# Expert MLP rework: the first product comes out already transposed, with each tile's first-layer weights staged into a double-buffered static copy by ScalarE and VectorE

A Trainium2 kernel in raw Bass, reviewed for correctness before it was run.

## The reference

~~~python
import numpy as np
import jax
import jax.numpy as jnp
def _softmax(x, axis=-1):
    return jax.nn.softmax(x, axis=axis)
def _gelu(x):
    return jax.nn.gelu(x, approximate=True)
def _silu(x):
    return jax.nn.silu(x)
def _sigmoid(x):
    return jax.nn.sigmoid(x)
def _layernorm(x, axis=-1, eps=1e-05):
    m = jnp.mean(x, axis=axis, keepdims=True)
    v = jnp.var(x, axis=axis, keepdims=True)
    return (x - m) / jnp.sqrt(v + eps)
def _scatter_add(tgt, idx, src, axis=0):
    return tgt.at[idx].add(src)
def _segment_sum(src, seg, n):
    return jax.ops.segment_sum(src, seg, n)
kernel_name = 'mk_audio_tower_d1_tok_audfeat768_r4_5dee88'
def setup_inputs(seed: int=0):
    np.random.seed(seed)
    _w = jnp.asarray
    def _rec_inputs():
        import jax
        import jax.numpy as jnp
        _rk = jax.random.key(seed)
        x = -0.000253961 + 1 * jax.random.normal(jax.random.fold_in(_rk, 1), (64, 90, 250), jnp.float32)
        return x
    x = _rec_inputs()
    def _L0_tok_setup():
        import jax, jax.numpy as jnp
        import numpy as np
        CHANNELS = 90
        PATCH = 16
        EMBED = 192
        key = jax.random.key(seed)
        k_x, k_w, k_b = jax.random.split(key, 3)
        in_feat = CHANNELS * PATCH
        x = jax.random.normal(k_x, (128, CHANNELS, 512), dtype=jnp.float32)
        bound = 1.0 / np.sqrt(in_feat)
        W = jax.random.uniform(k_w, (EMBED, in_feat), dtype=jnp.float32, minval=-bound, maxval=bound)
        b = jax.random.uniform(k_b, (EMBED,), dtype=jnp.float32, minval=-bound, maxval=bound)
        return {'x': x, 'W': W, 'b': b}
    _L0_tok_all = _L0_tok_setup()
    _L0_tok_in = {k: v for k, v in _L0_tok_all.items() if k in ('W', 'b')}
    del _L0_tok_all
    def _L0_attn_setup():
        import math
        import jax, jax.numpy as jnp
        import numpy as np
        B, N, D_IN, D_OUT = (8, 512, 192, 192)
        key = jax.random.key(seed)
        k1, k2, k3 = jax.random.split(key, 3)
        x = jax.random.normal(k1, (B, N, D_IN), dtype=jnp.float32)
        W_qkv = jax.random.normal(k2, (D_IN, 3 * D_OUT), dtype=jnp.float32) * (1.0 / math.sqrt(D_IN))
        b_qkv = jax.random.normal(k3, (3 * D_OUT,), dtype=jnp.float32) * 0.02
        return {'x': x, 'W_qkv': W_qkv, 'b_qkv': b_qkv}
    _L0_attn_all = _L0_attn_setup()
    _L0_attn_in = {k: v for k, v in _L0_attn_all.items() if k in ('W_qkv', 'b_qkv')}
    del _L0_attn_all
    def _L0_ffn_setup():
        import jax, jax.numpy as jnp
        import numpy as np
        E = 16
        K = 4
        H = 192
        I = 384
        LIMIT = 7.0
        ALPHA = 1.702
        EPS = 1e-05
        def rmsnorm(x, scale):
            xf = x.astype(jnp.float32)
            inv = jax.lax.rsqrt(jnp.mean(xf * xf, axis=-1, keepdims=True) + EPS)
            return (xf * inv).astype(x.dtype) * scale
        def swiglu(x, limit=LIMIT, alpha=ALPHA):
            x_glu = x[..., ::2]
            x_lin = x[..., 1::2]
            x_glu = jnp.minimum(x_glu, limit)
            x_lin = jnp.clip(x_lin, -limit, limit)
            return x_glu * jax.nn.sigmoid(alpha * x_glu) * (x_lin + 1.0)
        key = jax.random.key(seed)
        ks = jax.random.split(key, 7)
        s = 0.02
        return {'x': jax.random.normal(ks[0], (2, 256, H), dtype=jnp.float32), 'norm_scale': jnp.ones((H,), dtype=jnp.float32), 'gate_w': jax.random.normal(ks[1], (E, H), dtype=jnp.float32) * s, 'gate_b': jnp.zeros((E,), dtype=jnp.float32), 'mlp1_w': jax.random.normal(ks[2], (E, 2 * I, H), dtype=jnp.float32) * s, 'mlp1_b': jax.random.normal(ks[3], (E, 2 * I), dtype=jnp.float32) * s, 'mlp2_w': jax.random.normal(ks[4], (E, H, I), dtype=jnp.float32) * s, 'mlp2_b': jax.random.normal(ks[5], (E, H), dtype=jnp.float32) * s}
    _L0_ffn_all = _L0_ffn_setup()
    _L0_ffn_in = {k: v for k, v in _L0_ffn_all.items() if k in ('norm_scale', 'gate_w', 'gate_b', 'mlp1_w', 'mlp1_b', 'mlp2_w', 'mlp2_b')}
    del _L0_ffn_all
    return {'x': x, 'L0_tok_W': _L0_tok_in['W'], 'L0_tok_b': _L0_tok_in['b'], 'L0_attn_W_qkv': _L0_attn_in['W_qkv'], 'L0_attn_b_qkv': _L0_attn_in['b_qkv'], 'L0_ffn_norm_scale': _L0_ffn_in['norm_scale'], 'L0_ffn_gate_w': _L0_ffn_in['gate_w'], 'L0_ffn_gate_b': _L0_ffn_in['gate_b'], 'L0_ffn_mlp1_w': _L0_ffn_in['mlp1_w'], 'L0_ffn_mlp1_b': _L0_ffn_in['mlp1_b'], 'L0_ffn_mlp2_w': _L0_ffn_in['mlp2_w'], 'L0_ffn_mlp2_b': _L0_ffn_in['mlp2_b']}
def reference(x, L0_tok_W, L0_tok_b, L0_attn_W_qkv, L0_attn_b_qkv, L0_ffn_norm_scale, L0_ffn_gate_w, L0_ffn_gate_b, L0_ffn_mlp1_w, L0_ffn_mlp1_b, L0_ffn_mlp2_w, L0_ffn_mlp2_b):
    import jax
    import jax.numpy as jnp
    def _L0_tok_ref(x, W, b):
        import jax, jax.numpy as jnp
        import numpy as np
        CHANNELS = 90
        PATCH = 16
        EMBED = 192
        B, C, T = x.shape
        n = T // PATCH
        patches = x[:, :, :n * PATCH].reshape(B, C, n, PATCH)
        patches = patches.transpose(0, 2, 1, 3).reshape(B, n, C * PATCH)
        return jnp.einsum('bnf,ef->bne', patches, W) + b
    def _L0_attn_ref(x, W_qkv, b_qkv):
        import math
        import jax, jax.numpy as jnp
        import numpy as np
        B, N, D_IN, D_OUT = (8, 512, 192, 192)
        d_out = D_OUT
        qkv = jnp.einsum('bnd,de->bne', x, W_qkv) + b_qkv
        q = qkv[:, :, :d_out]
        k = qkv[:, :, d_out:2 * d_out]
        v = qkv[:, :, 2 * d_out:3 * d_out]
        scale = 1.0 / math.sqrt(d_out)
        scores = jnp.einsum('bqd,bkd->bqk', q, k) * scale
        attn = jax.nn.softmax(scores, axis=-1)
        context = jnp.einsum('bqk,bkd->bqd', attn, v)
        return context
    def _L0_ffn_ref(x, norm_scale, gate_w, gate_b, mlp1_w, mlp1_b, mlp2_w, mlp2_b):
        import jax, jax.numpy as jnp
        import numpy as np
        E = 16
        K = 4
        H = 192
        I = 384
        LIMIT = 7.0
        ALPHA = 1.702
        EPS = 1e-05
        def rmsnorm(x, scale):
            xf = x.astype(jnp.float32)
            inv = jax.lax.rsqrt(jnp.mean(xf * xf, axis=-1, keepdims=True) + EPS)
            return (xf * inv).astype(x.dtype) * scale
        def swiglu(x, limit=LIMIT, alpha=ALPHA):
            x_glu = x[..., ::2]
            x_lin = x[..., 1::2]
            x_glu = jnp.minimum(x_glu, limit)
            x_lin = jnp.clip(x_lin, -limit, limit)
            return x_glu * jax.nn.sigmoid(alpha * x_glu) * (x_lin + 1.0)
        B, T, _ = x.shape
        t = rmsnorm(x, norm_scale)
        g = jnp.einsum('bth,eh->bte', t, gate_w) + gate_b
        top_vals, top_idx = jax.lax.top_k(g, K)
        route_w = jax.nn.softmax(top_vals, axis=-1)
        t_flat = t.reshape(B * T, H)
        idx_flat = top_idx.reshape(B * T, K)
        w_flat = route_w.reshape(B * T, K)
        onehot = jax.nn.one_hot(idx_flat, E, dtype=t_flat.dtype)
        comb = jnp.einsum('nke,nk->ne', onehot, w_flat)
        h = jnp.einsum('nh,ech->nec', t_flat, mlp1_w) + mlp1_b
        a = swiglu(h)
        y = jnp.einsum('nec,ehc->neh', a, mlp2_w) + mlp2_b
        out_flat = jnp.einsum('neh,ne->nh', y, comb)
        return x + out_flat.reshape(B, T, H)
    h = _L0_tok_ref(x, L0_tok_W, L0_tok_b)
    h = h + _L0_attn_ref(_layernorm(h, axis=-1), L0_attn_W_qkv, L0_attn_b_qkv)
    h = h + _L0_ffn_ref(_layernorm(h, axis=-1), L0_ffn_norm_scale, L0_ffn_gate_w, L0_ffn_gate_b, L0_ffn_mlp1_w, L0_ffn_mlp1_b, L0_ffn_mlp2_w, L0_ffn_mlp2_b)
    return h
_drawn_inputs = setup_inputs
def setup_inputs(seed=0):
    import zlib
    import numpy as np
    out = dict(_drawn_inputs(seed))
    spreads = {'L0_ffn_norm_scale': (1.0, 0.6), 'L0_ffn_gate_b': (0.0, 0.71)}
    factors = {'L0_ffn_gate_w': 3.405,
     'L0_ffn_mlp1_w': 3.057,
     'L0_ffn_mlp1_b': 8.0,
     'L0_ffn_mlp2_w': 2.977,
     'L0_ffn_mlp2_b': 8.0}
    for name, (base, spread) in spreads.items():
        noise = np.random.default_rng([zlib.crc32(name.encode()), seed]).standard_normal(out[name].shape)
        drawn = base * np.exp(spread * noise) if base else spread * noise
        out[name] = jnp.asarray(drawn.astype(out[name].dtype))
    for name, factor in factors.items():
        out[name] = (out[name] * factor).astype(out[name].dtype)
    return out
~~~

## The kernel before

This version passed the check below.

Parts that the change does not touch are left out, as marked.

~~~python
from contextlib import ExitStack
import concourse.bass as bass
from concourse import mybir
F32 = mybir.dt.float32
F16 = mybir.dt.float16
I32 = mybir.dt.int32
U32 = mybir.dt.uint32
ALU = mybir.AluOpType
ACT = mybir.ActivationFunctionType
AX = mybir.AxisListType
CLIPS, CHANNELS, PATCH, SEQ = 64, 90, 16, 15
TOKENS = CLIPS * SEQ
TILES = 8
TT = TOKENS // TILES
FEAT = CHANNELS * PATCH
FC = 12
FK = FEAT // FC
H = 192
HC = 2
HK = H // HC
E, K, I = 16, 4, 384
IC = I // 128
SLOTS = 128
SLOT_BITS = 7
MT = TOKENS * K // SLOTS + E - 1
PAIRS = TILES * K
AHEAD = 2
EPS = 1e-5
LIMIT, ALPHA = 7.0, 1.702
SCALE = 1.0 / float(H) ** 0.5
OFF_CLIP = -1.0e30
ROW = H + E
W1E = HC * 2 * I
W2E = IC * H
RING = 3
GATHERS = 4
GROUP = 4
SETTLED = 12
FIRST = (0, 2, 6, FC)
EARLY = TILES - 2
POOL_EVERY = 3
def audio_tower_kernel(nc, x, tok_w, tok_b, qkv_w, qk_b, v_b, norm_scale, gate_w, gate_b,
                       w1, b1, w2, b2, out):
    ctx = ExitStack()
    with ctx:
        def sb(name, shape, dt=F32):
            return ctx.enter_context(nc.sbuf_tensor(name, shape, dt))
        def sem(name):
            return ctx.enter_context(nc.semaphore(name))
        t_rows = nc.dram_tensor("t_rows", (TOKENS, ROW), F32).ap()
        w1_sb = sb("w1_sb", [128, E * W1E])
        w2_sb = sb("w2_sb", [128, E * W2E])
        tokw = sb("tokw", [128, FC * H])
        tokw_sb = tokw[0:FK, :].rearrange("p (c n) -> p c n", c=FC)
        qkvw = sb("qkvw", [128, HC * (3 * H + 2)])
        qkvw_sb = qkvw[0:HK, :].rearrange("p (c n) -> p c n", c=HC)
# ... lines 57 to 62 left out
        gateb_sb = sb("gateb_sb", [TT, E])
        ident = sb("ident", [128, 128])
        clip_mask = sb("clip_mask", [TT, TT])
        before = sb("before", [TT, SLOTS], F16)
        ones = sb("ones", [TT, SLOTS], F16)
        iota_e = sb("iota_e", [TT, E])
        iota_s = sb("iota_s", [TT, SLOTS], F16)
        token_id = sb("token_id", [TT, TILES])
        pad_row = sb("pad_row", [SLOTS, 2])
        lower = sb("lower", [E, TILES, E], F16)
        eps_sb = sb("eps_sb", [TT, 1])
        minus_half = sb("minus_half", [TT, 1])
        uc = sb("uc", [TT, 2, H])
        x_sb = sb("x_sb", [FK, RING * FC * TT])
        h = sb("h", [TT, TILES, H])
        hn_all = sb("hn_all", [128, TILES * H])
# ... lines 79 to 107 left out
        topif = sb("topif", [TT, TILES, K])
        nh = TILES * K * E
        hot = tokw[0:TT, 0:nh].rearrange("p (i k e) -> p i k e", i=TILES, k=K)
        prod = tokw[0:TT, nh:2 * nh].rearrange("p (i k e) -> p i k e", i=TILES, k=K)
        hot3 = tokw[0:TT, 0:nh].rearrange("p (c e) -> p c e", e=E)
        prod3 = tokw[0:TT, nh:2 * nh].rearrange("p (c e) -> p c e", e=E)
        mask = sb("mask", [TT, TILES, E], F16)
        dv = sb("dv", [TT, TILES, K])
        ev = sb("ev", [TT, TILES, K])
        es = sb("es", [TT, TILES])
        route = sb("route", [TT, TILES, K])
        comb = sb("comb", [TT, TILES, E])
        comb_prod = qkvw[0:TT, 0:K * TILES * E].rearrange("p (k i e) -> p k i e", k=K, i=TILES)
        combT = sb("combT", [E, TILES, TT])
        cnt_i = tokw[0:E, 2 * nh:2 * nh + 2 * TT].bitcast(I32).rearrange("p (a t) -> p a t", a=2)
        cnt_t = sb("cnt_t", [E, TT], F16)
        cnt_c = sb("cnt_c", [E, 1])
        upto = sb("upto", [E, E], F16)
        iota_c = sb("iota_c", [E, MT])
        ended = sb("ended", [E, MT], F16)
        o = K * TILES * E
        pos_i = qkvw[0:TT, o:o + 3 * PAIRS].bitcast(I32).rearrange("p (a c) -> p a c", a=3)
        pos_lo = qkvw[0:TT, o + 3 * PAIRS:o + 4 * PAIRS]
        pos_hi = qkvw[0:TT, o + 4 * PAIRS:o + 5 * PAIRS].bitcast(F16)[:, 0:PAIRS]
        owner = sb("owner", [1, -(-MT // GROUP) * GROUP], I32)
        pad_now = sb("pad_now", [SLOTS, MT])
        get_row = sb("get_row", [SLOTS, MT], U32)
        put_row = sb("put_row", [SLOTS, MT], U32)
        xg = [hn_all[:, c * ROW:(c + 1) * ROW] for c in range(GATHERS)]
        ysb = [hn_all[:, GATHERS * ROW + c * H:GATHERS * ROW + (c + 1) * H] for c in range(RING)]
        weight = sb("weight", [SLOTS, GATHERS])
        xT = sb("xT", [HK + 1, 2, HC, SLOTS])
        glu, lin, sig, gs = (ln2_all[:, n * I:(n + 1) * I] for n in range(4))
        act_a = tokw[:, 2 * nh:2 * nh + I]
        aT = tokw[:, 2 * nh + I:2 * nh + 2 * I].rearrange("p (c t) -> p c t", c=IC)
        x_ring = x_sb[:, :].rearrange("p (r c t) -> p r c t", r=RING, c=FC)
        half = x_sb[:, :].bitcast(F16)
        nl = PAIRS * SLOTS
        nr = PAIRS * MT
        lo_hot = half[:, 0:nl].rearrange("p (c s) -> p c s", c=PAIRS)
        hi_val = half[:, nl:nl + 2 * nr].rearrange("p (c v m) -> p c v m", c=PAIRS, v=2)
        o = (nl + 2 * nr) // 2
        landed = x_sb[0:1, o:o + 2 * MT].bitcast(I32).rearrange("p (b m) -> p b m", b=2)
        before_it = x_sb[0:1, o + 2 * MT:o + 2 * (2 * MT + RING)].bitcast(I32).rearrange("p (b m) -> p b m", b=2)
        o += 2 * (2 * MT + RING)
        owned = x_sb[0:1, o:o + MT].bitcast(I32)
        bank = [ctx.enter_context(nc.psum_tensor(f"bank{n}", [128, 512], F32)) for n in range(8)]
        ps_emb = [bank[int(i == 1)][0:TT, 0:H] for i in range(TILES)]
        ps_hT = bank[2][0:HK, 0:HC * TT].rearrange("p (c t) -> p c t", c=HC)
        o = HC * (H + 1)
        ps_fold = bank[3][0:HK, 0:o].rearrange("p (c n) -> p c n", c=HC)
        ps_fold_k = bank[3][0:HK, o:o + HC]
        ps_fold_1 = bank[3][0:TT, o + HC:o + HC + 1]
        ps_key = bank[3][0:HK, 0:HC * TT].rearrange("p (c t) -> p c t", c=HC)
        ps_v = bank[4][0:TT, 0:H + 1]
        ps_s = bank[5][0:TT, 0:TT]
        ps_pT = bank[6][0:TT, 0:TT]
        ps_o = bank[7][0:TT, 0:H]
        late = [bank[int(i < TILES - 1)] for i in range(TILES)]
        ps_tT = [late[i][0:HK, 0:HC * TT].rearrange("p (c t) -> p c t", c=HC) for i in range(TILES)]
        ps_gate = [late[i][0:TT, HC * TT:HC * TT + E] for i in range(TILES)]
        ps_end = bank[7][0:E, 0:1]
        ps_owner = bank[7][0:1, 1:1 + MT]
        ps_rank = bank[4][0:TT, 0:TILES * E]
        ps_cnt = bank[5][0:E, 0:TT]
        ps_rows = bank[6][0:SLOTS, 0:2 * MT]
        ps_cT = [bank[n][0:E, 0:4 * TT].rearrange("p (c t) -> p c t", c=4) for n in (0, 1)]
        ps_b2 = [bank[n][0:TT, 0:2 * H].rearrange("p (c t) -> p c t", c=2) for n in (3, 2, 4, 5)]
        ps_glu = bank[0][:, 0:I]
        ps_lin = bank[1][:, 0:I]
        ps_aT = bank[2][:, 0:IC * SLOTS].rearrange("p (c t) -> p c t", c=IC)
        ps_xT = bank[3][0:HK, 0:HC * SLOTS].rearrange("p (c t) -> p c t", c=HC)
        ps_y = bank[4][:, 0:H]
        s_x = [sem(f"s_x{c}") for c in range(RING)]
        s_first = [sem(f"s_first{n}") for n in range(len(FIRST) - 1)]
        s_small = sem("s_small")
        s_qkvw = sem("s_qkvw")
        s_b1 = sem("s_b1")
        s_w = [sem(f"s_w{e}") for e in range(E)]
        s_ready = sem("s_ready")
        N_SMALL = 6
        s_tokb = sem("s_tokb")
        s_pool = sem("s_pool")
        s_const = sem("s_const")
        s_iotas = sem("s_iotas")
        s_emb = sem("s_emb")
        s_h = sem("s_h")
        s_stat = sem("s_stat")
        s_rstd = sem("s_rstd")
        s_hn = sem("s_hn")
        s_hT = sem("s_hT")
        s_hTc = sem("s_hTc")
        s_fold = sem("s_fold")
        s_foldc = sem("s_foldc")
        s_mask_c = sem("s_mask_c")
        s_key = sem("s_key")
        s_v = sem("s_v")
        s_keyc = sem("s_keyc")
        s_vc = sem("s_vc")
        s_s = sem("s_s")
        s_sm = sem("s_sm")
        s_nmax = sem("s_nmax")
        s_prob = sem("s_prob")
        s_pT = sem("s_pT")
# ... lines 212 to 237 left out
        s_cTc = sem("s_cTc")
        s_b2 = sem("s_b2")
        s_b2c = sem("s_b2c")
        s_cntc = sem("s_cntc")
        s_cnt = sem("s_cnt")
        s_end = sem("s_end")
        s_ended = sem("s_ended")
        s_own = sem("s_own")
        s_owner = sem("s_owner")
        s_apart = sem("s_apart")
        s_free = sem("s_free")
        s_uses = sem("s_uses")
        s_pos = sem("s_pos")
        s_hi = sem("s_hi")
        s_hi_val = sem("s_hi_val")
        s_hot = sem("s_hot")
        s_hot_pool = sem("s_hot_pool")
        s_rows = sem("s_rows")
        s_table = sem("s_table")
        s_base = sem("s_base")
        s_got = [sem(f"s_got{c}") for c in range(GATHERS)]
        s_put = [sem(f"s_put{c}") for c in range(RING)]
        s_base_out = sem("s_base_out")
        s_weight = sem("s_weight")
        s_xT = sem("s_xT")
        s_xTc = sem("s_xTc")
        s_glu = sem("s_glu")
        s_gluc = sem("s_gluc")
        s_sig = sem("s_sig")
        s_lin = sem("s_lin")
        s_linc = sem("s_linc")
        s_gs = sem("s_gs")
        s_a = sem("s_a")
        s_aT = sem("s_aT")
        s_aTc = sem("s_aTc")
        s_y = sem("s_y")
        s_yc = sem("s_yc")
        def owners(engine, g):
            n = min(GROUP, MT - GROUP * g)
            _, found = nc.values_load_multi_w_load_instructions(
                owner[0:1, GROUP * g:GROUP * g + n], engines=[engine], min_val=0, max_val=E - 1,
                skip_runtime_bounds_check_because="owner is a count of 0 or more, held to E - 1")
            return found
        block = ctx.enter_context(nc.Block())
        @block.sync
        def _(sp):
            for n in range(len(FIRST) - 1):
                c = slice(FIRST[n], FIRST[n + 1])
                sp.dma_start(tokw_sb[:, c, :], tok_w[:, c, :]).then_inc(s_first[n], 16)
                sp.dma_start(x_ring[:, 0, c], x[0][:, c, :]).then_inc(s_first[n], 16)
            def load_expert(e):
                sp.dma_start(w1_sb[0:HK, e * W1E:(e + 1) * W1E], w1[e]).then_inc(s_w[e], 16)
                sp.dma_start(w2_sb[:, e * W2E:(e + 1) * W2E], w2[e]).then_inc(s_w[e], 16)
            for i in range(1, TILES):
                if i >= RING:
                    sp.wait_ge(s_emb, i - RING + 1)
                sp.dma_start(x_ring[:, i % RING], x[i]).then_inc(s_x[i % RING], 16)
                if i == 1:
                    sp.dma_start(tokb_sb[:, :], tok_b.broadcast_to([TT, H])).then_inc(s_tokb, 16)
                if i == RING - 1:
                    sp.dma_start(vb_sb[:, :], v_b.broadcast_to([TT, H])).then_inc(s_small, 16)
                    sp.dma_start(nscale_sb[:, :], norm_scale.broadcast_to([TT, H])).then_inc(s_small, 16)
                    sp.dma_start(gateb_sb[:, :], gate_b.broadcast_to([TT, E])).then_inc(s_small, 16)
                    sp.dma_start(qkb_sb[:, :], qk_b).then_inc(s_small, 16)
                    sp.dma_start(gatew_sb[:, :, :], gate_w).then_inc(s_small, 16)
                    sp.dma_start(b2_sb[:, :], b2).then_inc(s_small, 16)
                    sp.dma_start(qkvw_sb[:, :, 0:3 * H + 1], qkv_w).then_inc(s_qkvw, 16)
                    sp.dma_start(w1_sb[HK:HK + 1, :].rearrange("p (e c n) -> p e c n", e=E, c=HC)[:, :, HC - 1, :],
                                 b1).then_inc(s_b1, 16)
                if i >= RING:
# ... lines 308 to 310 left out
            for e in range(E):
                sp.wait_ge(s_w[e], 32)
                sp.sem_inc(s_ready, 1)
            sp.wait_ge(s_base_out, 32)
            for c in range(RING):
                sp.wait_ge(s_put[c], 16 * len(range(c, MT, RING)))
        @block.gpsimd
        def _(pool):
# ... lines 319 to 326 left out
            link(g.memset(minus_half[:, :], -0.5))
            link(g.memset(ident[:, :], 0.0))
            g.affine_select(out=ident[:, :], in_=ident[:, :], compare_op=ALU.not_equal, fill=1.0, base=0,
                            pattern=[[-1, 128]], channel_multiplier=1).then_inc(s_const, 1)
            link(g.memset(clip_mask[:, :], 0.0))
# ... lines 332 to 338 left out
            g.affine_select(out=before[:, :], in_=before[:, :], compare_op=ALU.is_ge, fill=0.0, base=-1,
                            pattern=[[1, SLOTS]], channel_multiplier=-1).then_inc(s_const, 1)
            link(g.memset(lower[:, :, :], float(SLOTS)))
            g.affine_select(out=lower[:, :, :], in_=lower[:, :, :], compare_op=ALU.is_ge, fill=0.0, base=-1,
                            pattern=[[0, TILES], [1, E]], channel_multiplier=-1).then_inc(s_const, 1)
# ... lines 344 to 346 left out
            pool.wait_ge(s_const, 6)
            g.memset(xT[HK:HK + 1, :, :, :], 1.0).then_inc(s_const, 1)
            pool.wait_ge(s_const, 7)
            g.iota(int_sb[:, 0, :], pattern=[[1, 160]], base=0, channel_multiplier=0).then_inc(s_iotas, 1)
# ... lines 351 to 397 left out
            def gather(m, slot):
                g.indirect_dma_start(out=xg[slot], out_offset=None, in_=t_rows,
                                     in_offset=bass.IndirectOffsetOnAxis(ap=get_row[:, m:m + 1], axis=0),
                                     ).then_inc(s_got[slot], 16)
            def scatter(m):
# ... lines 403 to 407 left out
                for back, uses in held:
                    pool.wait_ge(s_put[(m - back) % RING], uses)
                    pool.sem_inc(s_free, 1)
                pool.wait_ge(s_yc, m + 1)
                g.indirect_dma_start(out=out,
                                     out_offset=bass.IndirectOffsetOnAxis(ap=put_row[:, m:m + 1], axis=0),
                                     in_=ysb[m % RING], in_offset=None, compute_op=ALU.add,
                                     ).then_inc(s_put[m % RING], 16)
# ... lines 416 to 436 left out
        def _(act):
            a = nc.scalar
            def copy_hT(i):
                act.wait_ge(s_hT, i + 1)
                if i >= 2:
                    act.wait_ge(s_v, i - 1)
                    act.wait_ge(s_s, i - 1)
                a.copy(hT[:, i % 2], ps_hT).then_inc(s_hTc, 1)
            def softmax(i):
                act.wait_ge(s_nmax, i + 1)
# ... lines 447 to 450 left out
            def copy_pT(i):
                act.wait_ge(s_pT, i + 1)
                if i >= 1:
                    act.wait_ge(s_o, i)
                a.copy(probT[:, :], ps_pT).then_inc(s_pTc, 1)
            def copy_v(i):
                act.wait_ge(s_v, i + 1)
                if i >= 2:
                    act.wait_ge(s_o, i - 1)
                a.copy(v[:, i % 2, :], ps_v).then_inc(s_vc, 1)
            def copy_tT(i):
                act.wait_ge(s_tT, i + 1)
                if i >= 2:
                    act.wait_ge(s_gate, i - 1)
                a.copy(tT[:, i % 2], ps_tT[i]).then_inc(s_tTc, 1)
            def store_t(i):
                act.wait_ge(s_t, i + 1)
                act.dma_start(t_rows[i * TT:(i + 1) * TT, 0:H], hn[:, i, :]).then_inc(s_trow, 16)
            act.wait_ge(s_fold, 1)
            a.copy(fold[:, :, :], ps_fold[:, :, 0:H]).then_inc(s_foldc, 1)
            a.activation(fold_k[:, :], ps_fold_k, ACT.Copy, scale=SCALE).then_inc(s_foldc, 1)
            a.activation(fold_q, ps_fold[:, :, H], ACT.Copy, scale=SCALE).then_inc(s_foldc, 1)
# ... lines 473 to 476 left out
                    softmax(i - 1)
                    copy_pT(i - 1)
                if i >= 3:
                    copy_tT(i - 3)
                if i < TILES:
                    copy_v(i)
                if i + 1 < TILES:
                    copy_hT(i + 1)
                if i >= 3:
                    store_t(i - 3)
            act.wait_ge(s_dv, 1)
            a.activation(ev[:, :, :], dv[:, :, :], ACT.Exp).then_inc(s_ev, 1)
            act.wait_ge(s_w[0], 32)
            act.dma_start(out[TOKENS:TOKENS + SLOTS, :], w2_sb[:, 0:H]).then_inc(s_base_out, 16)
            act.wait_ge(s_comb, 1)
            act.dma_start(t_rows.rearrange("(i p) n -> p i n", p=TT)[:, :, H:ROW], comb[:, :, :]).then_inc(s_trow, 16)
            for n in range(2):
                act.wait_ge(s_cT, n + 1)
                a.copy(combT[:, 4 * n:4 * n + 4, :], ps_cT[n]).then_inc(s_cTc, 1)
            act.wait_ge(s_hi, 1)
            for i in range(TILES):
                c = slice(K * i, K * i + K)
                a.activation(hi_val[:, c, 0, :], hi_val[:, c, 1, :], ACT.Copy,
                             scale=token_id[:, i:i + 1]).then_inc(s_hi_val, 1)
            a.activation(sig[:, 0:1], pad_row[:, 0:1], ACT.Sigmoid)
            act.wait_ge(s_owner, 1)
            experts = []
            def copy_xT(j):
                act.wait_ge(s_xT, j + 1)
                if j >= 2:
                    act.wait_ge(s_lin, j - 1)
                a.copy(xT[0:HK, j % 2], ps_xT).then_inc(s_xTc, 1)
            def copy_weight(j):
                if j % GROUP == 0:
                    experts.extend(owners(mybir.EngineType.Activation, j // GROUP))
                if j >= GATHERS:
                    act.wait_ge(s_yc, j + 1 - GATHERS)
                slot = j % GATHERS
                a.copy(weight[:, slot:slot + 1], xg[slot][:, bass.ds(experts[j] + H, 1)]).then_inc(s_weight, 1)
            def copy_aT(j):
                act.wait_ge(s_aT, j + 1)
                if j >= 1:
                    act.wait_ge(s_y, j)
                a.copy(aT[:, :, :], ps_aT).then_inc(s_aTc, 1)
            def copy_y(j):
                act.wait_ge(s_y, j + 1)
                if j >= RING:
                    act.wait_ge(s_put[j % RING], 16 * (j // RING))
                act.wait_ge(s_weight, j + 1)
                slot = j % GATHERS
                a.activation(ysb[j % RING], ps_y, ACT.Copy, scale=weight[:, slot:slot + 1]).then_inc(s_yc, 1)
            copy_xT(0)
            copy_weight(0)
            act.wait_ge(s_b2c, 4)
            act.dma_start(out[0:TOKENS, :].rearrange("(i p) n -> p i n", p=TT), h[:, :, :]).then_inc(s_base_out, 16)
            for j in range(MT):
                if j >= 1:
                    copy_aT(j - 1)
                act.wait_ge(s_gluc, j + 1)
                if j >= 1:
                    act.wait_ge(s_gs, j)
                a.activation(sig, glu, ACT.Sigmoid, scale=ALPHA).then_inc(s_sig, 1)
                if j + 1 < MT:
                    copy_xT(j + 1)
                    copy_weight(j + 1)
                if j >= 1:
                    copy_y(j - 1)
            copy_aT(MT - 1)
            copy_y(MT - 1)
        @block.vector
        def _(dve):
            d = nc.vector
            n = 0
            def link(ins):
                nonlocal n
                n += 1
                ins.then_inc(s_dve, 1)
                dve.wait_ge(s_dve, n)
            dve.wait_ge(s_iotas, 3)
            d.tensor_copy(iota_e[:, :], int_sb[0:TT, 0, 0:E])
            d.tensor_copy(iota_s[:, :], int_sb[0:TT, 0, 0:SLOTS])
            d.tensor_copy(token_id[:, :], int_sb[0:TT, 1, 0:TILES])
            d.tensor_copy(iota_c[:, :], int_sb[0:E, 0, 0:MT])
            link(d.tensor_copy(pad_row[:, 0:1], int_sb[:, 2, 0:1]))
            d.tensor_scalar(pad_row[:, 1:2], pad_row[:, 0:1], -1.0, None, ALU.mult)
            dve.wait_ge(s_tokb, 16)
            def embed(i):
                dve.wait_ge(s_emb, i + 1)
                d.tensor_tensor(h[:, i, :], ps_emb[i], tokb_sb[:, :], ALU.add).then_inc(s_h, 1)
                dve.wait_ge(s_h, i + 1)
                link(d.bn_stats(bn[:, i, :], h[:, i, :]))
                d.bn_aggr(mv[:, i, :], bn[:, i, :]).then_inc(s_stat, 1)
            def normalise(i):
                dve.wait_ge(s_rstd, i + 1)
                d.tensor_scalar(hn[:, i, :], h[:, i, :], mv[:, i, 0:1], rstd[:, i:i + 1],
                                ALU.subtract, ALU.mult).then_inc(s_hn, 1)
            def scores(i):
                dve.wait_ge(s_s, i + 1)
                dve.wait_ge(s_vc, i + 1)
                if i >= 1:
                    dve.wait_ge(s_prob, i)
# ... lines 578 to 679 left out
            dve.wait_ge(s_cnt, 1)
            link(d.tensor_scalar(cnt_i[:, 0, :], ps_cnt, float(SLOTS - 1), None, ALU.add))
            link(d.tensor_scalar(cnt_i[:, 1, :], cnt_i[:, 0, :], SLOT_BITS, None, ALU.arith_shift_right))
            d.tensor_copy(cnt_t[:, :], cnt_i[:, 1, :]).then_inc(s_cntc, 1)
# ... lines 684 to 686 left out
            with nc.allow_low_precision("whole numbers"):
                link(d.tensor_reduce(pos_i[:, 0, :], prod3, AX.X, ALU.add))
            d.tensor_scalar(pos_i[:, 1, :], pos_i[:, 0, :], SLOTS - 1, None, ALU.bitwise_and)
            link(d.tensor_scalar(pos_i[:, 2, :], pos_i[:, 0, :], SLOT_BITS, None, ALU.arith_shift_right))
            d.tensor_copy(pos_lo, pos_i[:, 1, :]).then_inc(s_pos, 1)
# ... lines 692 to 697 left out
            d.tensor_scalar(ended[:, :], iota_c[:, :], cnt_c[:, 0:1], None, ALU.is_ge).then_inc(s_ended, 1)
            for c in [c for c in range(PAIRS) if c % POOL_EVERY < POOL_EVERY - 1]:
                d.tensor_scalar(lo_hot[:, c, :], iota_s[:, :], pos_lo[:, c:c + 1], None,
                                ALU.is_equal).then_inc(s_hot, 1)
            dve.wait_ge(s_own, 1)
            d.tensor_scalar(owner[:, 0:MT], ps_owner, float(E - 1), None, ALU.min).then_inc(s_owner, 1)
            d.tensor_copy(owned[:, :], ps_owner).then_inc(s_owner, 1)
            dve.wait_ge(s_rows, 1)
            d.tensor_copy(get_row[:, :], ps_rows[:, 0:MT]).then_inc(s_table, 1)
            link(d.tensor_scalar(pad_now[:, :], ps_rows[:, MT:2 * MT], pad_row[:, 1:2], pad_row[:, 0:1],
                                 ALU.mult, ALU.add))
            d.tensor_tensor(put_row[:, :], pad_now[:, :], ps_rows[:, 0:MT], ALU.add).then_inc(s_table, 1)
            dve.wait_ge(s_owner, 2)
            for back in (1, 2):
                d.tensor_tensor(landed[:, back - 1, back:MT], owned[:, back:MT], owned[:, 0:MT - back],
                                ALU.not_equal).then_inc(s_apart, 1)
            dve.wait_ge(s_apart, 2)
            for back in (1, 2):
                d.scalar_tensor_tensor(out=landed[:, back - 1, back:MT], in0=owned[:, back:MT],
                                       scalar=float(E), in1=landed[:, back - 1, back:MT],
                                       op0=ALU.is_ge, op1=ALU.max).then_inc(s_apart, 1)
            dve.wait_ge(s_apart, 4)
            dve.wait_ge(s_uses, 2)
            for back in (1, 2):
                ins = d.scalar_tensor_tensor(out=landed[:, back - 1, back:MT], in0=landed[:, back - 1, back:MT],
                                             scalar=16.0, in1=before_it[:, back - 1, 0:MT - back],
                                             op0=ALU.mult, op1=ALU.add)
            ins.then_inc(s_table, 1)
            dve.wait_ge(s_base, TILES)
            for q in range(4):
                dve.wait_ge(s_b2, q + 1)
                d.tensor_tensor(h[:, 2 * q:2 * q + 2, :], h[:, 2 * q:2 * q + 2, :], ps_b2[q],
                                ALU.add).then_inc(s_b2c, 1)
            for j in range(MT):
                dve.wait_ge(s_glu, j + 1)
                if j >= 1:
                    dve.wait_ge(s_sig, j)
                    dve.wait_ge(s_gs, j)
                d.tensor_scalar(glu, ps_glu, LIMIT, None, ALU.min).then_inc(s_gluc, 1)
                dve.wait_ge(s_sig, j + 1)
                if j >= 1:
                    dve.wait_ge(s_a, j)
                d.tensor_tensor(gs, glu, sig, ALU.mult).then_inc(s_gs, 1)
                dve.wait_ge(s_lin, j + 1)
                d.tensor_scalar(lin, ps_lin, LIMIT, -LIMIT, ALU.min, ALU.max).then_inc(s_linc, 1)
                dve.wait_ge(s_linc, j + 1)
                dve.wait_ge(s_gs, j + 1)
                if j >= 1:
                    dve.wait_ge(s_aT, j)
                d.scalar_tensor_tensor(out=act_a, in0=lin, scalar=1.0, in1=gs,
                                       op0=ALU.add, op1=ALU.mult).then_inc(s_a, 1)
        @block.tensor
        def _(pe):
            t = nc.tensor
            def turn_h(i):
                pe.wait_ge(s_hn, i + 1)
                if i >= 1:
                    pe.wait_ge(s_hTc, i)
                for c in range(HC):
                    ins = t.transpose(ps_hT[:, c, :], hn[:, i, c * HK:(c + 1) * HK], ident[0:TT, 0:TT])
                ins.then_inc(s_hT, 1)
            def embed(i):
                if i >= 1:
                    pe.wait_ge(s_x[i % RING], 16 * (i // RING + (i % RING > 0)))
                if i >= 2:
                    pe.wait_ge(s_h, i if i > 2 else 1)
                for c in range(FC):
                    if i == 0 and c in FIRST:
                        pe.wait_ge(s_first[FIRST.index(c)], 32)
                    ins = t.matmul(ps_emb[i], x_ring[:, i % RING, c, :], tokw_sb[:, c, :],
                                   start=(c == 0), stop=(c == FC - 1))
                ins.then_inc(s_emb, 1)
            def fold_weights():
                def product(dst, lhs, rhs):
                    for c in range(HC):
                        ins = t.matmul(dst, lhs(c), rhs(c), start=(c == 0), stop=(c == HC - 1))
                    return ins
                for m in range(HC):
                    wq = lambda c: qkvw_sb[:, c, m * HK:(m + 1) * HK]
                    wk = lambda c: qkvw_sb[:, c, H + m * HK:H + (m + 1) * HK]
                    product(ps_fold[:, m, :], wq, lambda c: qkvw_sb[:, c, H:2 * H + 1])
                    product(ps_fold_k[:, m:m + 1], wk, lambda c: qkb_sb[:, c:c + 1])
                product(ps_fold_1, lambda c: qkb_sb[:, c:c + 1].to_broadcast([HK, TT]),
# ... lines 781 to 807 left out
            def turn_p(i):
                pe.wait_ge(s_prob, i + 1)
                if i >= 1:
                    pe.wait_ge(s_pTc, i)
                t.transpose(ps_pT, prob[:, :], ident[0:TT, 0:TT]).then_inc(s_pT, 1)
            def context(i):
                pe.wait_ge(s_pTc, i + 1)
# ... lines 815 to 818 left out
            def turn_t(i):
# ... lines 820 to 824 left out
                for c in range(HC):
                    ins = t.transpose(ps_tT[i][:, c, :], uc[:, i % 2, c * HK:(c + 1) * HK], ident[0:TT, 0:TT])
                ins.then_inc(s_tT, 1)
            def gate(i):
# ... lines 829 to 833 left out
            def count(lo, hi):
                for i in range(lo, hi):
                    ins = t.matmul(ps_cnt, mask[:, i, :], ones[:, 0:TT], start=(i == 0), stop=(i == TILES - 1))
                return ins
            for i in range(AHEAD):
                embed(i)
# ... lines 840 to 880 left out
            pe.wait_ge(s_logit, TILES)
            for n in range(2):
                for i in range(4):
                    ins = t.transpose(ps_cT[n][:, i, :], comb[:, 4 * n + i, :], ident[0:TT, 0:TT])
                ins.then_inc(s_cT, 1)
            def bias2(q):
                pe.wait_ge(s_cTc, q // 2 + 1)
                for i in range(2):
                    ins = t.matmul(ps_b2[q][:, i, :], combT[:, 2 * q + i, :], b2_sb[:, :],
                                   start=True, stop=True)
                ins.then_inc(s_b2, 1)
            bias2(0)
            pe.wait_ge(s_ended, 1)
            t.matmul(ps_owner, ones[0:E, 0:1], ended[:, :], start=True, stop=True).then_inc(s_own, 1)
            for c in range(PAIRS):
                if c % K == 0:
                    by_pool = (c + K) // POOL_EVERY
                    pe.wait_ge(s_hot, c + K - by_pool)
                    pe.wait_ge(s_hot_pool, by_pool)
                    pe.wait_ge(s_hi_val, c // K + 1)
                ins = t.matmul(ps_rows, lo_hot[:, c, :], hi_val[:, c, :, :],
                               start=(c == 0), stop=(c == PAIRS - 1))
            ins.then_inc(s_rows, 1)
            pe.wait_ge(s_pos, 1)
            for q in range(1, 4):
                bias2(q)
            pe.wait_ge(s_b1, 16)
            experts = []
            def turn_x(j):
                pe.wait_ge(s_got[j % GATHERS], 16 * (j // GATHERS + 1))
                for c in range(HC):
                    ins = t.transpose(ps_xT[:, c, :], xg[j % GATHERS][:, c * HK:(c + 1) * HK], ident[:, :])
                ins.then_inc(s_xT, 1)
            def up(j, part, dst):
                for c in range(HC):
                    rows = HK + (c == HC - 1)
                    ins = t.matmul(dst, xT[0:rows, j % 2, c, :],
                                   w1_sb[0:rows, bass.ds(experts[j] * W1E + (2 * c + part) * I, I)],
                                   start=(c == 0), stop=(c == HC - 1))
                return ins
            def turn_a(j):
                pe.wait_ge(s_a, j + 1)
                if j >= 1:
                    pe.wait_ge(s_aTc, j)
                for c in range(IC):
                    ins = t.transpose(ps_aT[:, c, :], act_a[:, c * 128:(c + 1) * 128], ident[:, :])
                ins.then_inc(s_aT, 1)
            def down(j):
                pe.wait_ge(s_aTc, j + 1)
                if j >= 1:
                    pe.wait_ge(s_yc, j)
                for c in range(IC):
                    ins = t.matmul(ps_y, aT[:, c, :], w2_sb[:, bass.ds(experts[j] * W2E + c * H, H)],
                                   start=(c == 0), stop=(c == IC - 1))
                ins.then_inc(s_y, 1)
            pe.wait_ge(s_b2c, 1)
            turn_x(0)
            pe.wait_ge(s_owner, 1)
            experts.extend(owners(mybir.EngineType.PE, 0))
            for j in range(MT):
                if j < SETTLED:
                    pe.wait_ge(s_ready, pe.value_load(owner[0:1, j:j + 1], min_val=0, max_val=E - 1) + 1)
                if j == SETTLED:
                    pe.wait_ge(s_ready, E)
                pe.wait_ge(s_xTc, j + 1)
                if j >= 1:
                    pe.wait_ge(s_gluc, j)
                up(j, 0, ps_glu).then_inc(s_glu, 1)
                if j >= 1:
                    if j == 1:
                        pe.wait_ge(s_b2c, 4)
                    turn_a(j - 1)
                if j + 1 < MT:
                    if (j + 1) % GROUP == 0:
                        experts.extend(owners(mybir.EngineType.PE, (j + 1) // GROUP))
                    turn_x(j + 1)
                if j >= 1:
                    pe.wait_ge(s_linc, j)
                up(j, 1, ps_lin).then_inc(s_lin, 1)
                if j >= 1:
                    down(j - 1)
            turn_a(MT - 1)
            down(MT - 1)
def kernel(**inputs):
    import numpy as np
    import concourse.bacc as bacc
    from concourse.bass_utils import run_bass_kernel_spmd
    a = {k: np.asarray(v) for k, v in inputs.items()}
    x = a["x"][:, :, :SEQ * PATCH].reshape(TILES, CLIPS // TILES, CHANNELS, SEQ, PATCH)
    x = x.transpose(0, 2, 4, 1, 3).reshape(TILES, FC, FK, TT).transpose(0, 2, 1, 3)
    w1 = a["L0_ffn_mlp1_w"].reshape(E, I, 2, HC, HK).transpose(0, 4, 3, 2, 1).reshape(E, HK, W1E)
    b1 = a["L0_ffn_mlp1_b"].reshape(E, I, 2).transpose(0, 2, 1).reshape(1, E, 2 * I)
    w2 = a["L0_ffn_mlp2_w"].reshape(E, H, IC, 128).transpose(0, 3, 2, 1).reshape(E, 128, W2E)
    w = a["L0_attn_W_qkv"]
    arrays = {
        "x": x,
        "tok_w": a["L0_tok_W"].reshape(H, FC, FK).transpose(2, 1, 0),
        "tok_b": a["L0_tok_b"].reshape(1, H),
        "qkv_w": np.concatenate([w[:, 0:H].T.reshape(HC, HK, H), w[:, H:2 * H].T.reshape(HC, HK, H),
                                 a["L0_attn_b_qkv"][H:2 * H].reshape(HC, HK, 1),
                                 w[:, 2 * H:].reshape(HC, HK, H)], axis=2).transpose(1, 0, 2),
        "qk_b": a["L0_attn_b_qkv"][:2 * H].reshape(4, HK).transpose(1, 0),
        "v_b": a["L0_attn_b_qkv"][2 * H:].reshape(1, H),
        "norm_scale": a["L0_ffn_norm_scale"].reshape(1, H),
        "gate_w": a["L0_ffn_gate_w"].reshape(E, HC, HK).transpose(2, 1, 0),
        "gate_b": a["L0_ffn_gate_b"].reshape(1, E),
        "w1": w1,
        "b1": b1,
        "w2": w2,
        "b2": a["L0_ffn_mlp2_b"],
    }
    arrays = {f"in_{k}": np.ascontiguousarray(v) for k, v in arrays.items()}
    nc = bacc.Bacc("TRN2", target_bir_lowering=False, num_devices=1)
    args = [nc.dram_tensor(k, v.shape, mybir.dt.from_np(v.dtype), kind="ExternalInput").ap()
            for k, v in arrays.items()]
    out = nc.dram_tensor("out", (TOKENS + SLOTS, H), F32, kind="ExternalOutput").ap()
    audio_tower_kernel(nc, *args, out)
    r = run_bass_kernel_spmd(nc, [arrays], core_ids=[0])
    return r.results[0]["out"][:TOKENS].reshape(CLIPS, SEQ, H)
~~~

## The change

The expert loop used to compute token-major activations, transpose them on TensorE and copy them out of PSUM before the second product. Now the weights are the stationary operand and `xT` the moving one, so `ps_glu` and `ps_lin` hold hidden units on partitions, and the activation goes straight into a double-buffered `aT` that `down` uses. To give those matmuls static weight addresses, ScalarE and VectorE each copy half of the chosen expert's `w1` into `stage`, one tile ahead. TensorE announces arrived experts through `s_here`, and the two copies report through `s_stage`.

~~~diff
--- before.py
+++ after.py
@@ -137,17 +137,17 @@
         ysb = [hn_all[:, GATHERS * ROW + c * H:GATHERS * ROW + (c + 1) * H] for c in range(RING)]
         weight = sb("weight", [SLOTS, GATHERS])
         xT = sb("xT", [HK + 1, 2, HC, SLOTS])
         glu, lin, sig, gs = (ln2_all[:, n * I:(n + 1) * I] for n in range(4))
-        act_a = tokw[:, 2 * nh:2 * nh + I]
-        aT = tokw[:, 2 * nh + I:2 * nh + 2 * I].rearrange("p (c t) -> p c t", c=IC)
+        aT = tokw[:, 2 * nh:2 * nh + 2 * I].rearrange("p (b n) -> p b n", b=2)
         x_ring = x_sb[:, :].rearrange("p (r c t) -> p r c t", r=RING, c=FC)
         half = x_sb[:, :].bitcast(F16)
         nl = PAIRS * SLOTS
         nr = PAIRS * MT
         lo_hot = half[:, 0:nl].rearrange("p (c s) -> p c s", c=PAIRS)
         hi_val = half[:, nl:nl + 2 * nr].rearrange("p (c v m) -> p c v m", c=PAIRS, v=2)
         o = (nl + 2 * nr) // 2
+        stage = x_sb[0:HK + 1, 0:2 * W1E].rearrange("p (b c n) -> p b c n", b=2, c=HC)
         landed = x_sb[0:1, o:o + 2 * MT].bitcast(I32).rearrange("p (b m) -> p b m", b=2)
         before_it = x_sb[0:1, o + 2 * MT:o + 2 * (2 * MT + RING)].bitcast(I32).rearrange("p (b m) -> p b m", b=2)
         o += 2 * (2 * MT + RING)
         owned = x_sb[0:1, o:o + MT].bitcast(I32)
@@ -174,9 +174,8 @@
         ps_cT = [bank[n][0:E, 0:4 * TT].rearrange("p (c t) -> p c t", c=4) for n in (0, 1)]
         ps_b2 = [bank[n][0:TT, 0:2 * H].rearrange("p (c t) -> p c t", c=2) for n in (3, 2, 4, 5)]
         ps_glu = bank[0][:, 0:I]
         ps_lin = bank[1][:, 0:I]
-        ps_aT = bank[2][:, 0:IC * SLOTS].rearrange("p (c t) -> p c t", c=IC)
         ps_xT = bank[3][0:HK, 0:HC * SLOTS].rearrange("p (c t) -> p c t", c=HC)
         ps_y = bank[4][:, 0:H]
         s_x = [sem(f"s_x{c}") for c in range(RING)]
         s_first = [sem(f"s_first{n}") for n in range(len(FIRST) - 1)]
@@ -267,10 +266,10 @@
         s_lin = sem("s_lin")
         s_linc = sem("s_linc")
         s_gs = sem("s_gs")
         s_a = sem("s_a")
-        s_aT = sem("s_aT")
-        s_aTc = sem("s_aTc")
+        s_here = sem("s_here")
+        s_stage = sem("s_stage")
         s_y = sem("s_y")
         s_yc = sem("s_yc")
         def owners(engine, g):
             n = min(GROUP, MT - GROUP * g)
@@ -506,33 +505,36 @@
                 if j >= 2:
                     act.wait_ge(s_lin, j - 1)
                 a.copy(xT[0:HK, j % 2], ps_xT).then_inc(s_xTc, 1)
             def copy_weight(j):
-                if j % GROUP == 0:
-                    experts.extend(owners(mybir.EngineType.Activation, j // GROUP))
                 if j >= GATHERS:
                     act.wait_ge(s_yc, j + 1 - GATHERS)
                 slot = j % GATHERS
                 a.copy(weight[:, slot:slot + 1], xg[slot][:, bass.ds(experts[j] + H, 1)]).then_inc(s_weight, 1)
-            def copy_aT(j):
-                act.wait_ge(s_aT, j + 1)
-                if j >= 1:
-                    act.wait_ge(s_y, j)
-                a.copy(aT[:, :, :], ps_aT).then_inc(s_aTc, 1)
+            def stage_half(j):
+                if j == 0:
+                    act.wait_ge(s_rows, 1)
+                act.wait_ge(s_here, min(j, SETTLED) + 1)
+                if j >= 2:
+                    act.wait_ge(s_lin, j - 1)
+                if j % GROUP == 0:
+                    experts.extend(owners(mybir.EngineType.Activation, j // GROUP))
+                a.copy(stage[0:HK, j % 2, 0, :], w1_sb[0:HK, bass.ds(experts[j] * W1E, 2 * I)]).then_inc(s_stage, 1)
             def copy_y(j):
                 act.wait_ge(s_y, j + 1)
                 if j >= RING:
                     act.wait_ge(s_put[j % RING], 16 * (j // RING))
                 act.wait_ge(s_weight, j + 1)
                 slot = j % GATHERS
                 a.activation(ysb[j % RING], ps_y, ACT.Copy, scale=weight[:, slot:slot + 1]).then_inc(s_yc, 1)
+            stage_half(0)
             copy_xT(0)
             copy_weight(0)
             act.wait_ge(s_b2c, 4)
             act.dma_start(out[0:TOKENS, :].rearrange("(i p) n -> p i n", p=TT), h[:, :, :]).then_inc(s_base_out, 16)
             for j in range(MT):
-                if j >= 1:
-                    copy_aT(j - 1)
+                if j + 1 < MT:
+                    stage_half(j + 1)
                 act.wait_ge(s_gluc, j + 1)
                 if j >= 1:
                     act.wait_ge(s_gs, j)
                 a.activation(sig, glu, ACT.Sigmoid, scale=ALPHA).then_inc(s_sig, 1)
@@ -540,9 +542,8 @@
                     copy_xT(j + 1)
                     copy_weight(j + 1)
                 if j >= 1:
                     copy_y(j - 1)
-            copy_aT(MT - 1)
             copy_y(MT - 1)
         @block.vector
         def _(dve):
             d = nc.vector
@@ -727,9 +728,21 @@
             for q in range(4):
                 dve.wait_ge(s_b2, q + 1)
                 d.tensor_tensor(h[:, 2 * q:2 * q + 2, :], h[:, 2 * q:2 * q + 2, :], ps_b2[q],
                                 ALU.add).then_inc(s_b2c, 1)
+            experts = []
+            def stage_half(j):
+                dve.wait_ge(s_here, min(j, SETTLED) + 1)
+                if j >= 2:
+                    dve.wait_ge(s_lin, j - 1)
+                if j % GROUP == 0:
+                    experts.extend(owners(mybir.EngineType.DVE, j // GROUP))
+                d.tensor_copy(stage[:, j % 2, 1, :],
+                              w1_sb[0:HK + 1, bass.ds(experts[j] * W1E + 2 * I, 2 * I)]).then_inc(s_stage, 1)
+            stage_half(0)
             for j in range(MT):
+                if j + 1 < MT:
+                    stage_half(j + 1)
                 dve.wait_ge(s_glu, j + 1)
                 if j >= 1:
                     dve.wait_ge(s_sig, j)
                     dve.wait_ge(s_gs, j)
@@ -741,11 +754,11 @@
                 dve.wait_ge(s_lin, j + 1)
                 d.tensor_scalar(lin, ps_lin, LIMIT, -LIMIT, ALU.min, ALU.max).then_inc(s_linc, 1)
                 dve.wait_ge(s_linc, j + 1)
                 dve.wait_ge(s_gs, j + 1)
-                if j >= 1:
-                    dve.wait_ge(s_aT, j)
-                d.scalar_tensor_tensor(out=act_a, in0=lin, scalar=1.0, in1=gs,
+                if j >= 2:
+                    dve.wait_ge(s_y, j - 1)
+                d.scalar_tensor_tensor(out=aT[:, j % 2], in0=lin, scalar=1.0, in1=gs,
                                        op0=ALU.add, op1=ALU.mult).then_inc(s_a, 1)
         @block.tensor
         def _(pe):
             t = nc.tensor
@@ -910,57 +923,56 @@
                 pe.wait_ge(s_got[j % GATHERS], 16 * (j // GATHERS + 1))
                 for c in range(HC):
                     ins = t.transpose(ps_xT[:, c, :], xg[j % GATHERS][:, c * HK:(c + 1) * HK], ident[:, :])
                 ins.then_inc(s_xT, 1)
-            def up(j, part, dst):
-                for c in range(HC):
-                    rows = HK + (c == HC - 1)
-                    ins = t.matmul(dst, xT[0:rows, j % 2, c, :],
-                                   w1_sb[0:rows, bass.ds(experts[j] * W1E + (2 * c + part) * I, I)],
-                                   start=(c == 0), stop=(c == HC - 1))
-                return ins
-            def turn_a(j):
-                pe.wait_ge(s_a, j + 1)
-                if j >= 1:
-                    pe.wait_ge(s_aTc, j)
-                for c in range(IC):
-                    ins = t.transpose(ps_aT[:, c, :], act_a[:, c * 128:(c + 1) * 128], ident[:, :])
-                ins.then_inc(s_aT, 1)
-            def down(j):
-                pe.wait_ge(s_aTc, j + 1)
-                if j >= 1:
-                    pe.wait_ge(s_yc, j)
-                for c in range(IC):
-                    ins = t.matmul(ps_y, aT[:, c, :], w2_sb[:, bass.ds(experts[j] * W2E + c * H, H)],
-                                   start=(c == 0), stop=(c == IC - 1))
-                ins.then_inc(s_y, 1)
-            pe.wait_ge(s_b2c, 1)
-            turn_x(0)
-            pe.wait_ge(s_owner, 1)
-            experts.extend(owners(mybir.EngineType.PE, 0))
-            for j in range(MT):
+            def here(j):
                 if j < SETTLED:
                     pe.wait_ge(s_ready, pe.value_load(owner[0:1, j:j + 1], min_val=0, max_val=E - 1) + 1)
                 if j == SETTLED:
                     pe.wait_ge(s_ready, E)
+                if j <= SETTLED:
+                    pe.sem_inc(s_here, 1)
+            def up(j, part, dst):
+                for m in range(IC):
+                    for c in range(HC):
+                        rows = HK + (c == HC - 1)
+                        o = part * I + m * 128
+                        ins = t.matmul(dst[:, m * SLOTS:(m + 1) * SLOTS], stage[0:rows, j % 2, c, o:o + 128],
+                                       xT[0:rows, j % 2, c, :], start=(c == 0), stop=(c == HC - 1))
+                return ins
+            def down(j):
+                pe.wait_ge(s_a, j + 1)
+                if j >= 1:
+                    pe.wait_ge(s_yc, j)
+                for c in range(IC):
+                    ins = t.matmul(ps_y, aT[:, j % 2, c * SLOTS:(c + 1) * SLOTS], w2_sb[:, bass.ds(experts[j] * W2E + c * H, H)],
+                                   start=(c == 0), stop=(c == IC - 1))
+                ins.then_inc(s_y, 1)
+            pe.wait_ge(s_owner, 1)
+            here(0)
+            here(1)
+            pe.wait_ge(s_b2c, 1)
+            turn_x(0)
+            experts.extend(owners(mybir.EngineType.PE, 0))
+            for j in range(MT):
+                if j + 2 < MT:
+                    here(j + 2)
+                pe.wait_ge(s_stage, 2 * (j + 1))
                 pe.wait_ge(s_xTc, j + 1)
                 if j >= 1:
                     pe.wait_ge(s_gluc, j)
                 up(j, 0, ps_glu).then_inc(s_glu, 1)
-                if j >= 1:
-                    if j == 1:
-                        pe.wait_ge(s_b2c, 4)
-                    turn_a(j - 1)
                 if j + 1 < MT:
                     if (j + 1) % GROUP == 0:
                         experts.extend(owners(mybir.EngineType.PE, (j + 1) // GROUP))
+                    if j == 0:
+                        pe.wait_ge(s_b2c, 4)
                     turn_x(j + 1)
                 if j >= 1:
                     pe.wait_ge(s_linc, j)
                 up(j, 1, ps_lin).then_inc(s_lin, 1)
                 if j >= 1:
                     down(j - 1)
-            turn_a(MT - 1)
             down(MT - 1)
 def kernel(**inputs):
     import numpy as np
     import concourse.bacc as bacc
~~~

## The check

The check is the build for the chip, then a run in the instruction-level simulator with its race detector on. The run must end, and the outputs must be finite and agree with the reference within bounds. The ways it can end:

A. it passes
B. a data race: two accesses to the same memory (SBUF, PSUM or DRAM) that nothing orders, a PSUM bank conflict among them
C. a semaphore race: a wait that different increments can meet, or an increment or clear that is not ordered with a wait and can change what the wait sees
D. deadlock or hang: instructions wait on each other for ever, whether the build finds the cycle, the simulator stops, or the run times out
E. NaN or inf turns up in an output or on the way
F. wrong values: finite, but they differ from the reference by more than the check allows
G. a read of memory that was never written or still holds another tile's data, or an access out of bounds
H. the build refuses the kernel: no space, an operand or instruction that the hardware rules do not allow, or a check of the builder such as low-precision accumulation
I. the chip stops the program with an error

## The review, before the run

**Semaphore `s_stage` (least trusted).** Two engines increment it. ScalarE does so after `a.copy(stage[0:HK, j % 2, 0, :], ...)` and VectorE after `d.tensor_copy(stage[:, j % 2, 1, :], ...)`. TensorE waits on the sum: `pe.wait_ge(s_stage, 2 * (j + 1))`. That is sound only if neither engine can post half j+1 before the other has posted half j.

- For j >= 1 the loop supplies this order. Before ScalarE's half j+1 it has waited for `s_gluc >= j`, which VectorE posts after its half j. Before VectorE's half j+1 it has waited for `s_sig >= j`, which ScalarE posts after its half j. Both rest on in-order completion within an engine.
- For j = 0 nothing supplies it. VectorE runs `stage_half(0)` and then, as the first statement of trip 0, `stage_half(1)`. The `s_lin` wait starts at `if j >= 2`, so half 1 waits only for `s_here >= 2`. TensorE posts that with `here(0)`, `here(1)`, before any staging is needed.
- ScalarE likewise reaches its half 1 after `act.wait_ge(s_b2c, 4)` and `s_here >= 2`. VectorE posts the fourth `s_b2c` before its own half 0.

So `s_stage >= 2` can be met by {ACT0, DVE0}, {ACT0, ACT1} or {DVE0, DVE1}. In the last two, `up(0, 0, ps_glu)` reads a half of `stage[:, 0]` that is not written yet.

Likely timing favours the right pair, since ACT0 starts well before VectorE finishes its four bias adds. However, DVE0, preceded by four register loads, and ACT1 both start near the fourth `s_b2c`. No line closes this. The Trainium skill's page "DMA: Bandwidth & Descriptors" describes the same hazard for two transfers that share a semaphore. Elsewhere this kernel keeps producers apart, as with `s_hot` and `s_hot_pool`.

**`stage` memory.** It covers x_sb columns 0 to 3072; `landed` starts at (4096 + 2880)/2 = 3488, so the live index tables survive. It overlaps `lo_hot` and `hi_val`, whose last reader posts `s_rows`; both engines wait for that. Reuse at j >= 2 waits for `s_lin >= j-1`, so `up(j-2)` has finished. Safe.

**Weights and b1.** SP posts `s_ready` after `s_w[e]`; TensorE waits and posts `s_here`. There are 13 increments (j = 0..12) against `min(j, SETTLED) + 1`, at most 13. VectorE also reads row 96, the b1 row; TensorE waits for `s_b1` before `here(0)`, so that is ordered through it. Safe.

**Layout.** w1 is (HK, HC, 2, I) per expert, so half c starts at c*768 and `part * I + m * 128` picks the right 128 columns. Row 96 is used only for c = 1, where b1 and the ones row of `xT` are written. `aT` chunk c matches w2 chunk c. The largest dynamic end is 15*1536 + 1536 = 24576, the tensor's width.

**`aT`.** It ends at column 1024 + 768 = 1792 of 2304. The write at j >= 2 waits for `s_y >= j-1`, so `down(j-2)` is finished. `down(j)` waits for `s_a >= j+1`. Safe.

**PSUM.** Three accumulation groups share a bank one after another, each finished before the next starts. `s_gluc`, `s_linc`, `s_xTc` and `s_yc` guard reuse of banks 0, 1, 3 and 4. Waiting for `s_b2c >= 4` at trip 0 still precedes `down(0)`. Bank 2 drops out of the expert loop.

**Registers.** ScalarE's `owners` call moved into `stage_half(j)`, which always precedes `copy_weight(j)`. VectorE waits for `s_owner` before its loads. Safe.

**Deadlock.** Half j+1 needs `here(j+1)` and `up(j-1, 1)`, both in TensorE trip j-1. `s_a` and `s_yc` lag as before. No cycle found.

**Numerics.** Still fp32 with the same contractions.

Chances: A 0.14, B 0.13, C 0.66, D 0.02, E 0.01, F 0.01, G 0.01, H 0.02, I 0.00.

Forecast: C.

## The result

The version failed with a semaphore race.

~~~text
SemaphoreRace: PE (I-5240) waits for semaphore $214 s_stage >= 2, which can be met by Activation (I-1821) (incremented it to 1), DVE (I-3549) (incremented it to 2) and also by DVE (I-3549) (incremented it to 2), DVE (I-3559) (incremented it to 3): on hardware the wait may pass after either.
~~~

## The repair

A later version passed the same check. Against the failing version:

~~~diff
--- before.py
+++ after.py
@@ -262,19 +262,20 @@
         s_xTc = sem("s_xTc")
         s_glu = sem("s_glu")
         s_gluc = sem("s_gluc")
         s_sig = sem("s_sig")
         s_lin = sem("s_lin")
         s_linc = sem("s_linc")
         s_gs = sem("s_gs")
         s_a = sem("s_a")
         s_here = sem("s_here")
-        s_stage = sem("s_stage")
+        s_stage_0 = sem("s_stage_0")
+        s_stage_1 = sem("s_stage_1")
         s_y = sem("s_y")
         s_yc = sem("s_yc")
         def owners(engine, g):
             n = min(GROUP, MT - GROUP * g)
             _, found = nc.values_load_multi_w_load_instructions(
                 owner[0:1, GROUP * g:GROUP * g + n], engines=[engine], min_val=0, max_val=E - 1,
                 skip_runtime_bounds_check_because="owner is a count of 0 or more, held to E - 1")
             return found
         block = ctx.enter_context(nc.Block())
@@ -512,19 +513,19 @@
                 a.copy(weight[:, slot:slot + 1], xg[slot][:, bass.ds(experts[j] + H, 1)]).then_inc(s_weight, 1)
             def stage_half(j):
                 if j == 0:
                     act.wait_ge(s_rows, 1)
                 act.wait_ge(s_here, min(j, SETTLED) + 1)
                 if j >= 2:
                     act.wait_ge(s_lin, j - 1)
                 if j % GROUP == 0:
                     experts.extend(owners(mybir.EngineType.Activation, j // GROUP))
-                a.copy(stage[0:HK, j % 2, 0, :], w1_sb[0:HK, bass.ds(experts[j] * W1E, 2 * I)]).then_inc(s_stage, 1)
+                a.copy(stage[0:HK, j % 2, 0, :], w1_sb[0:HK, bass.ds(experts[j] * W1E, 2 * I)]).then_inc(s_stage_0, 1)
             def copy_y(j):
                 act.wait_ge(s_y, j + 1)
                 if j >= RING:
                     act.wait_ge(s_put[j % RING], 16 * (j // RING))
                 act.wait_ge(s_weight, j + 1)
                 slot = j % GATHERS
                 a.activation(ysb[j % RING], ps_y, ACT.Copy, scale=weight[:, slot:slot + 1]).then_inc(s_yc, 1)
             stage_half(0)
             copy_xT(0)
@@ -731,19 +732,19 @@
                                 ALU.add).then_inc(s_b2c, 1)
             experts = []
             def stage_half(j):
                 dve.wait_ge(s_here, min(j, SETTLED) + 1)
                 if j >= 2:
                     dve.wait_ge(s_lin, j - 1)
                 if j % GROUP == 0:
                     experts.extend(owners(mybir.EngineType.DVE, j // GROUP))
                 d.tensor_copy(stage[:, j % 2, 1, :],
-                              w1_sb[0:HK + 1, bass.ds(experts[j] * W1E + 2 * I, 2 * I)]).then_inc(s_stage, 1)
+                              w1_sb[0:HK + 1, bass.ds(experts[j] * W1E + 2 * I, 2 * I)]).then_inc(s_stage_1, 1)
             stage_half(0)
             for j in range(MT):
                 if j + 1 < MT:
                     stage_half(j + 1)
                 dve.wait_ge(s_glu, j + 1)
                 if j >= 1:
                     dve.wait_ge(s_sig, j)
                     dve.wait_ge(s_gs, j)
                 d.tensor_scalar(glu, ps_glu, LIMIT, None, ALU.min).then_inc(s_gluc, 1)
@@ -950,19 +951,20 @@
             pe.wait_ge(s_owner, 1)
             here(0)
             here(1)
             pe.wait_ge(s_b2c, 1)
             turn_x(0)
             experts.extend(owners(mybir.EngineType.PE, 0))
             for j in range(MT):
                 if j + 2 < MT:
                     here(j + 2)
-                pe.wait_ge(s_stage, 2 * (j + 1))
+                pe.wait_ge(s_stage_0, j + 1)
+                pe.wait_ge(s_stage_1, j + 1)
                 pe.wait_ge(s_xTc, j + 1)
                 if j >= 1:
                     pe.wait_ge(s_gluc, j)
                 up(j, 0, ps_glu).then_inc(s_glu, 1)
                 if j + 1 < MT:
                     if (j + 1) % GROUP == 0:
                         experts.extend(owners(mybir.EngineType.PE, (j + 1) // GROUP))
                     if j == 0:
                         pe.wait_ge(s_b2c, 4)
~~~

## Why

**The fault.** `s_stage` has two producers that nothing keeps apart at the start. ScalarE increments it after `a.copy(stage[0:HK, j % 2, 0, :], ...)`. VectorE increments it after `d.tensor_copy(stage[:, j % 2, 1, :], ...)`. TensorE waits for the sum with `pe.wait_ge(s_stage, 2 * (j + 1))`. A sum of 2 stands for "both halves of tile 0" only if neither engine can add 2 on its own first.

**Matching the message to the code.** The threshold 2 occurs only for j = 0, so PE (I-5240) waits in trip 0, in front of `up(0, 0, ps_glu)`. Each engine posts its halves in program order.

- Activation (I-1821) took the count to 1, so it is ScalarE's half 0.
- DVE (I-3549) took it to 2, and no VectorE increment came before, so it is VectorE's half 0.
- DVE (I-3559) took it to 3, so it is VectorE's half 1.

The message therefore says that {ACT 0, DVE 0} and {DVE 0, DVE 1} both satisfy the wait.

**Why the second set is possible.** VectorE calls `stage_half(0)` and, as the first statement of trip 0, `stage_half(1)`. Half 1 waits for `s_here >= 2` only, because the reuse guard `dve.wait_ge(s_lin, j - 1)` stands under `if j >= 2`. TensorE posts both counts with `here(0)` and `here(1)` before it looks at `s_stage`. In the lines shown, nothing on VectorE's path waits for ScalarE's half 0.

**Why only the first wait is loose.** VectorE's half 2 stands in trip 1, after trip 0 has waited for `s_sig >= 1`. ScalarE posts that after its own half 1, which it issues at the top of its trip 0. ScalarE's half 2 follows a wait for `s_gluc >= 1`, which VectorE posts after its half 1. Later trips repeat the pattern, so from j = 1 on neither engine can post half j + 1 before the other has posted half j.

**The repair.** ScalarE now increments `s_stage_0` and VectorE `s_stage_1`. TensorE waits for `pe.wait_ge(s_stage_0, j + 1)` and `pe.wait_ge(s_stage_1, j + 1)`. Each semaphore has one producer that increments in its program order. Count j + 1 can come only from halves 0 to j of that engine, however far the other has run. This cures the fault: VectorE may still stage tile 1 early, but its extra increment no longer stands in for ScalarE's missing one. The two declarations, the two `then_inc` edits and the two waits all belong to the cure. The diff contains nothing else.

**Not settled.** The run shows the intended pair coming first in the simulated order, so it shows no wrong value. How often hardware would take the other order is not shown. By the code, {ACT 0, ACT 1} is also unordered, because ScalarE's half 1 waits for `s_b2c >= 4`, which VectorE posts before its half 0. The message does not name that set.

## On a chip

Yes, it could do harm, though not through the set that the message names: the engines synchronise only through semaphores (the Trainium skill, "Trainium Architecture — The Big Picture"). With {DVE 0, DVE 1}, TensorE must still pass `pe.wait_ge(s_xTc, j + 1)`, which ScalarE posts in `copy_xT(0)` after its half 0. If ScalarE finishes in program order, that half is therefore written before `up(0, 0, ps_glu)` reads it. With {ACT 0, ACT 1} no other wait covers VectorE's half 0: if ScalarE's two copies finish before VectorE's first, `up(0, 0, ps_glu)` may read `stage[:, 0, 1, :]` before it is written. By the code that area still holds `lo_hot` data, so the rows of the first expert tile could get wrong values with nothing raised. This rests on the code and the tool's message; no chip run is shown.

## The review in hindsight

The forecast was right. The deciding step was to ask which increments can make up the sum of 2 that TensorE waits for in trip 0, and to see that VectorE issues `stage_half(1)` with "The `s_lin` wait starts at `if j >= 2`". It then listed {DVE0, DVE1}, the set in the tool's message. It also checked that `s_gluc` and `s_sig` order all later trips, which pins the fault to j = 0.

One remark is weak: "ACT0 starts well before VectorE finishes its four bias adds". ScalarE's half 0 waits for `s_here >= 1`, and TensorE posts that only after issuing `bias2(3)` and after `here(0)` has waited for the expert's weights. If `here(0)` comes late, ScalarE's half 0 and VectorE's half 0 are released together, so the lead claimed there has no line behind it. The forecast did not rest on it.

A second remark is wrong for one of its two sets: "In the last two, `up(0, 0, ps_glu)` reads a half of `stage[:, 0]` that is not written yet." For {DVE0, DVE1}, TensorE still waits for `s_xTc >= 1`, which ScalarE posts after its half 0 in program order. For {ACT0, ACT1} the remark stands. The semaphore race is there either way, because the `s_stage` wait itself can be met by different increments.

## What to carry to other kernels

When a step is split over two engines and both count into one semaphore, list every set of increments that reaches each threshold, not only the intended one. Look hardest at the first trips, where reuse guards such as `if j >= 2` are not active yet and a producer may run a whole buffer ahead. The repair gives each engine its own semaphore and waits on both; where that is done, check that each producer posts its increments in program order. DMAs from one issuing engine need not complete in order, so for them the Trainium skill's page "DMA: Bandwidth & Descriptors" asks for one semaphore per in-flight slot, not one per stream.
